# A change to a kernel

A Trainium2 kernel in raw Bass. Each change is traced through the code before it is run; then its result is given, and at the end why.

## The kernel

This version passes the check below. Parts that the changes do not touch are left out, as marked.

~~~python
from contextlib import ExitStack
import numpy as np
import concourse.bass as bass
from concourse import mybir
F32 = mybir.dt.float32
F16 = mybir.dt.float16
I32 = mybir.dt.int32
ALU = mybir.AluOpType
ACT = mybir.ActivationFunctionType
AX_X = mybir.AxisListType.X
NB, NT, NG = 4, 8, 4
T = NB * NT
N = NB * NT * NG
# ... lines 14 to 20 stand in the diff
TINY = 1e-30
EXPONENT = 0x7F800000
def where(n):
    return n // (NG * NT), n // NG % NT, n % NG
JBASE = [0]
for _n in range(N):
    JBASE.append(JBASE[-1] + where(_n)[1] + 1)
def quarter(n, q):
# ... lines 29 to 41 stand in the diff
    off, w = (128 if i == 4 else 0), 128 * (i + 1)
    cut = min(512 - off, w)
    return off, [(0, cut)] + ([(cut, w)] if w > cut else [])
# ... lines 45 to 48 left out
        self.eng, self.met = eng, {}
    def wait_ge(self, sem, value):
        if value > self.met.get(id(sem), 0):
            self.eng.wait_ge(sem, value)
            self.met[id(sem)] = value
class Memory:
    def __init__(self, ctx, nc):
# ... lines 56 to 67 left out
        self.mask = own("mask", [128, 1024])
        self.rope = own("rope", [128, NT, 2, 64])
        self.WM = own("WM", [128, NG, WIN], F16)
        self.WO = own("WO", [128, NG, 2, 2048], F16)
        self.K = own("K", [128, 4, 2048], F16)
# ... lines 73 to 76 left out
        self.wfh = own("wfh", [128, 4, 512], F16)
        self.wfl = own("wfl", [128, 4, 512], F16)
        self.X = own("X", [128, XSLOTS, 512])
# ... lines 80 to 84 left out
        self.junk = own("junk", [128, 192])
# ... lines 86 to 88 left out
        self.P = own("P", [128, 4, 1024])
        self.F = own("F", [128, FSLOTS, 2048], F16)
        self.FT = own("FT", [128, RING * 1024], F16)
        self.Q = own("Q", [128, 2, 12, 128], F16)
        self.QS = own("QS", [128, 2, 1536], F16)
        self.R1 = own("R1", [128, 4, 64])
        self.R2 = own("R2", [128, 4, 64])
        self.YH = own("YH", [128, 2, 512], F16)
        self.YL = own("YL", [128, 2, 512], F16)
# ... lines 98 to 104 stand in the diff
        self.ua = over("ua", "P", 0, [128, 2048])
        self.ub = over("ub", "P", 2048, [128, 2048])
        self.pa = over("pa", "F", 0, [128, 4, 256])
# ... lines 108 to 118 stand in the diff
        def bit(name, shape, dt=F32):
            nonlocal at
            t = over(name, "small", at, shape, dt)
# ... lines 122 to 141 left out
        self.G = bit("G", [128, 16])
        self.B = bit("B", [128, 8])
        self.bits = bit("bits", [128, 8])
        self.AL = bit("AL", [128, 8])
        self.IV = bit("IV", [128, 8])
        self.sq = bit("sq", [128, 2])
        self.sqp = bit("sqp", [128, 2])
        self.fsc = bit("fsc", [128, 1])
# ... lines 150 to 154 left out
        self.pS, self.pY = banks[0:2], [banks[2][:, 0:512], banks[2][:, 512:1024]]
        self.pU, self.pO = banks[3][:, 0:512], banks[3][:, 512:1024]
        self.pW = [banks[0][:, 0:512], banks[0][:, 512:1024], banks[1][:, 0:512], banks[1][:, 512:1024]]
    def over(self, name, base, at, shape, dt=F32):
        return self.nc.alloc_sbuf_tensor_at(name, shape, dt, offset=self.place[base] + 4 * at)
class Sems:
    def __init__(self, ctx, nc):
        def sem(name):
            return ctx.enter_context(nc.semaphore(name))
# ... lines 164 to 166 left out
        self.ld_ffn, self.ld_rope = sem("ld_ffn"), sem("ld_rope")
        self.ld_ua, self.ld_pe, self.ld_kv, self.ld_wo = sem("ld_ua"), sem("ld_pe"), sem("ld_kv"), sems("ld_wo", 4)
        self.ld_x, self.st_o, self.xt_in = sems("ld_x", XSLOTS), sem("st_o"), sem("xt_in")
        self.c_in, self.k_in, self.v_in = sem("c_in"), sem("k_in"), sem("v_in")
        self.const, self.wqs, self.nwq = sem("const"), sem("wqs"), sem("nwq")
        self.wd_sq, self.f_sq, self.q_sq, self.o_sq, self.kp_sq = (
# ... lines 173 to 179 stand in the diff
        self.xn, self.xh, self.xl, self.xg, self.xq = sem("xn"), sem("xh"), sem("xl"), sem("xg"), sem("xq")
        self.dm, self.fm, self.cr, self.od, self.ss = sem("dm"), sem("fm"), sem("cr"), sem("od"), sem("ss")
        self.ch, self.cl, self.k0, self.kr, self.kp, self.kh, self.kl = (
            sem("ch"), sem("cl"), sem("k0"), sem("kr"), sem("kp"), sem("kh"), sem("kl"))
        self.kvs, self.wt, self.we, self.wk, self.wm, self.wom = (
            sem("kvs"), sem("wt"), sem("we"), sem("wk"), sem("wm"), sem("wom"))
        self.wph, self.wpl, self.wrh, self.wrl, self.woh, self.wol = (
            sem("wph"), sem("wpl"), sem("wrh"), sem("wrl"), sem("woh"), sem("wol"))
        self.upe, self.up, self.ropeq, self.ropea = sem("upe"), sem("up"), sem("ropeq"), sem("ropea")
        self.qh, self.ql, self.ph, self.pl, self.q_in = sem("qh"), sem("ql"), sem("ph"), sem("pl"), sems("q_in", 2)
        self.s, self.mk, self.ex, self.sm, self.rc, self.fh, self.fl = (
# ... lines 191 to 209 stand in the diff
        self.downs = self.ffns = 0
    def down(self, t, bank):
# ... lines 212 to 217 left out
        for c in range(4):
            hi, lo = m.XT[:, c, :], m.XT[:, 4 + c, :]
# ... lines 220 to 224 left out
    def ffn(self, t, bank):
# ... lines 226 to 236 left out
class TensorQueries:
    def __init__(self, e, m, s):
        self.e, self.m, self.s = e, m, s
    def up(self, n):
# ... lines 241 to 243 left out
        W = m.WM[:, g, :]
# ... lines 245 to 248 left out
        e.eng.matmul(m.pU, hb, W[:, WMB:WMB + 512], start=False, stop=False)
        e.eng.matmul(m.pU, lb, W[:, WMB:WMB + 512], start=False, stop=True).then_inc(s.up, 1)
    def up_pe(self, n):
# ... lines 252 to 258 stand in the diff
        W, o = m.WM[:, g, :], m.pU[:, 0:256]
        hq, hb, lq, lb = (m.C[:, t % 2, k, :] for k in range(4))
        e.eng.matmul(o, hq, W[:, WQA:WQA + 256], start=True, stop=False)
# ... lines 262 to 264 left out
        e.eng.matmul(o, lb, W[:, WQB:WQB + 256], start=False, stop=True).then_inc(s.upe, 1)
def tensor_prologue(e, m, s, tiles, queries):
    ident = m.ident[:, :]
# ... lines 268 to 338 stand in the diff
        u = 4 * n + h
        off, cuts = score_cuts(i)
        base = key_slot(NT * b) * 128
        Q = m.Q[:, n % 2, :, :]
# ... lines 343 to 348 left out
        for lo, hi in cuts:
            o, keys = m.pS[u % 2][:, off + lo:off + hi], slice(base + lo, base + hi)
# ... lines 351 to 367 left out
        at = FT_AT[n] * 1024
        ft = m.FT[:, at:at + 1024 * (i + 1)].rearrange("p (h c q) -> p h c q", h=4, q=128)
        hi, lo = ft[:, :, j, :], ft[:, :, i + 1 + j, :]
# ... lines 371 to 380 left out
        W = m.WO[:, g, :, :]
# ... lines 382 to 414 left out
    def copy(self, dst, src, scale=1.0):
        return self.e.eng.activation(dst, src, ACT.Copy, scale=scale)
    def root(self, dst, src, eps, done, t):
        e, m = self.e, self.m
        e.eng.activation(dst, src, ACT.Ln, bias=m.eps[:, eps:eps + 1]).then_inc(done, 1)
        e.wait_ge(done, 2 * t + 1)
        e.eng.activation(dst, dst, ACT.Exp, scale=-0.5).then_inc(done, 1)
    def ln_root(self, t):
        e, m, s = self.e, self.m, self.s
        e.wait_ge(s.bn, t + 1)
        e.wait_ge(s.const, 4)
        self.root(m.SM[:, 2:3], m.MV[:, 1:2], 0, s.lnr, t)
    def rms_root(self, t):
        e, m, s = self.e, self.m, self.s
        e.wait_ge(s.ss, 3 * (t + 1))
        if t:
            e.wait_ge(s.cl, t)
            e.wait_ge(s.k0, t)
        self.root(m.RM[:, 2, :], m.SS[:, :], 1, s.rmr, t)
    def norm(self, t):
        e, m, s = self.e, self.m, self.s
        e.wait_ge(s.ln, t + 1)
        if t:
            e.wait_ge(s.xl, t)
            e.wait_ge(s.xq, t)
        e.eng.activation(m.XN[:, :], m.X[:, t % XSLOTS, :], ACT.Identity, bias=m.NM[:, :],
                         scale=m.SM[:, 4:5]).then_inc(s.xn, 1)
    def x_hi(self, t):
        e, m, s = self.e, self.m, self.s
        e.wait_ge(s.xn, t + 1)
        if t:
            e.wait_ge(s.xt_in, 16 * t)
        self.copy(m.XS[:, 0, :], m.XN[:, :]).then_inc(s.xh, 1)
    def down_out(self, t, bank):
        e, m, s = self.e, self.m, self.s
        e.wait_ge(s.dm, t + 1)
        if t:
            e.wait_ge(s.cl, t)
        self.copy(m.CR[:, :], bank[:, 0:384], m.IV[:, 0:1]).then_inc(s.cr, 1)
# ... lines 454 to 458 left out
        for j, (lo, hi) in enumerate(((0, 192), (192, 320), (320, 384))):
# ... lines 460 to 463 left out
    def parts_hi(self, t):
        e, m, s = self.e, self.m, self.s
        e.wait_ge(s.rms, t + 1)
        if t:
            e.wait_ge(s.c_in, 16 * t)
            e.wait_ge(s.k_in, 16 * t)
            e.wait_ge(s.v_in, 16 * t)
        self.copy(m.CC[:, 0, 0, 0:192], m.CR[:, 0:192], m.RM[:, 4, 0:1])
        self.copy(m.CC[:, 1, 0, 0:128], m.CR[:, 192:320], m.RM[:, 4, 1:2]).then_inc(s.ch, 1)
class ScalarQueries:
    def __init__(self, e, m, s):
        self.e, self.m, self.s = e, m, s
    def queries_hi(self, n):
        e, m, s = self.e, self.m, self.s
        e.wait_ge(s.up, n + 1)
        if n >= 2:
            e.wait_ge(s.q_in[n % 2], 16 * (n // 2))
        e.eng.activation(m.QS[:, n % 2, 0:512], m.pU, ACT.Copy).then_inc(s.qh, 1)
    def rotated_hi(self, n):
        e, m, s = self.e, self.m, self.s
        e.wait_ge(s.ropea, n + 1)
        if n >= 2:
            e.wait_ge(s.q_in[n % 2], 16 * (n // 2))
        e.eng.activation(m.QS[:, n % 2, 1024:1536].rearrange("p (h a d) -> p h a d", h=4, a=2)[:, :, 0, :],
                         m.R1[:, :, :], ACT.Copy).then_inc(s.ph, 1)
# ... lines 489 to 523 stand in the diff
        copy(m.WM[:, :, WQA:WQA + 256], m.pa[:, :, :], m.sqp[:, 0:1]).then_inc(s.wrh, 1)
        copy(m.WM[0:64, :, WQB:WQB + 256], m.pbw[0:64, :, :], m.sqp[0:64, 1:2]).then_inc(s.wrh, 1)
        copy(m.tmq[64:128, :, :], m.pbw[64:128, :, :], m.sqp[64:128, 1:2]).then_inc(s.wrh, 1)
    def outputs_out(o):
# ... lines 528 to 534 stand in the diff
    e.eng.dma_start(m.wq[:, 0:1], qn[0:128, :]).then_inc(s.ld_norm, 16)
    e.eng.dma_start(m.wq[0:64, 1:2], qn[128:192, :]).then_inc(s.ld_norm, 16)
    e.eng.dma_start(m.wq[64:128, 1:2], qn[128:192, :]).then_inc(s.ld_norm, 16)
    e.eng.dma_start(m.wkv[:, :], A["kv_norm"].rearrange("(n a) -> n a", a=1)).then_inc(s.ld_norm, 16)
# ... lines 539 to 544 left out
    tiles.x_hi(0)
    e.wait_ge(s.ld_down, 48)
# ... lines 547 to 606 stand in the diff
    def exponent(u):
        w = 128 * (where(u // 4)[1] + 1)
# ... lines 609 to 622 left out
    def load_x(t):
        if t >= XSLOTS:
            e.wait_ge(s.st_o, 16 * (t - XSLOTS + 1))
        e.eng.dma_start(m.X[:, t % XSLOTS, :], A["x"][t // NT, t % NT * 128:t % NT * 128 + 128, :]).then_inc(
            s.ld_x[t % XSLOTS], 16)
# ... lines 628 to 639 left out
    for n in range(N):
        t, g = divmod(n, NG)
        for q in range(4):
# ... lines 643 to 649 left out
            if u <= 4 * N:
                scaled_hi(u - 1)
# ... lines 652 to 662 stand in the diff
            if t and t + LEAD - 1 < T:
                if (g, q) == (0, 0):
# ... lines 665 to 688 left out
        self.link(e.eng.scalar_tensor_tensor(out=v[3], in0=v[2], scalar=-0.5, in1=v[2], op0=ALU.mult, op1=ALU.mult))
# ... lines 690 to 692 left out
        e.eng.scalar_tensor_tensor(out=v[4], in0=v[0], scalar=1.5, in1=v[2], op0=ALU.add, op1=ALU.mult).then_inc(done, 1)
    def stats(self, t):
        e, m, s = self.e, self.m, self.s
        e.wait_ge(s.ld_x[t % XSLOTS], 16 * (t // XSLOTS + 1))
        self.link(e.eng.bn_stats(m.ST[:, :], m.X[:, t % XSLOTS, :]))
        self.settle()
        if t:
            e.wait_ge(s.xn, t)
        e.eng.bn_aggr(m.MV[:, :], m.ST[:, :]).then_inc(s.bn, 1)
    def ln(self, t):
        e, m, s = self.e, self.m, self.s
        e.wait_ge(s.bn, t + 1)
        if t:
            e.wait_ge(s.xn, t)
        self.rsqrt([m.SM[:, k:k + 1] for k in range(5)], m.MV[:, 1:2], LN_EPS, (s.lnr, 2 * t + 2), s.rs)
        e.wait_ge(s.rs, t + 1)
        e.eng.scalar_tensor_tensor(out=m.NM[:, :], in0=m.MV[:, 0:1], scalar=-1.0, in1=m.SM[:, 4:5],
                                   op0=ALU.mult, op1=ALU.mult).then_inc(s.ln, 1)
# ... lines 711 to 719 left out
        e.eng.scalar_tensor_tensor(out=m.XS[:, 2, :], in0=m.XN[:, :], scalar=-0.33, in1=m.XG[:, :],
                                   op0=ALU.is_lt, op1=ALU.subtract).then_inc(s.xq, 1)
    def rms(self, t):
        e, m, s = self.e, self.m, self.s
        e.wait_ge(s.ss, 3 * (t + 1))
        if t:
            e.wait_ge(s.ch, t)
            e.wait_ge(s.cl, t)
        self.rsqrt([m.RM[:, k, :] for k in range(5)], m.SS[:, :], RMS_EPS, (s.rmr, 2 * t + 2), s.rms)
# ... lines 729 to 738 left out
        e.eng.scalar_tensor_tensor(out=m.KR[:, 0, :], in0=m.CR[:, 320:384], scalar=r[2], in1=m.nwk[:, :],
                                   op0=ALU.mult, op1=ALU.mult).then_inc(s.k0, 1)
        e.wait_ge(s.ch, t + 1)
        e.eng.scalar_tensor_tensor(out=m.CC[:, 0, 1, 0:192], in0=m.CR[:, 0:192], scalar=r[0],
                                   in1=m.CC[:, 0, 0, 0:192], op0=ALU.mult, op1=ALU.subtract)
        e.eng.scalar_tensor_tensor(out=m.CC[:, 1, 1, 0:128], in0=m.CR[:, 192:320], scalar=r[1],
                                   in1=m.CC[:, 1, 0, 0:128], op0=ALU.mult, op1=ALU.subtract).then_inc(s.cl, 1)
    def ffn_out(self, t, bank):
        e, m, s = self.e, self.m, self.s
        e.wait_ge(s.fm, t + 1)
        e.wait_ge(s.xn, t + 1)
        X = m.X[:, t % XSLOTS, :]
        e.eng.scalar_tensor_tensor(out=X, in0=bank, scalar=m.IV[:, 2:3], in1=X,
                                   op0=ALU.mult, op1=ALU.add).then_inc(s.od, 1)
# ... lines 753 to 758 left out
        src = m.pU[:, 0:256].rearrange("p (h d) -> p h d", h=4)
# ... lines 760 to 767 left out
    def queries_lo(self, n):
        e, m, s = self.e, self.m, self.s
        e.wait_ge(s.qh, n + 1)
        e.eng.tensor_tensor(m.QS[:, n % 2, 512:1024], m.pU, m.QS[:, n % 2, 0:512], ALU.subtract).then_inc(s.ql, 1)
def vector_prologue(e, m, s, tiles, queries):
    link, settle = tiles.link, tiles.settle
    def powers(dst, src):
        link(e.eng.tensor_tensor(m.B[:, dst], src, m.goal[:, dst], ALU.mult))
        settle()
        link(e.eng.tensor_tensor(m.AL[:, dst].bitcast(I32), m.B[:, dst].bitcast(I32), m.bits[:, dst].bitcast(I32),
                                 ALU.bitwise_and))
        settle()
        link(e.eng.reciprocal(m.IV[:, dst], m.AL[:, dst]))
        settle()
    def half(dst, src):
# ... lines 783 to 793 left out
    def lower(out, src, scale, hi, done):
        e.eng.scalar_tensor_tensor(out=out, in0=src, scalar=scale, in1=hi, op0=ALU.mult,
# ... lines 796 to 831 stand in the diff
    e.eng.tensor_scalar(m.wq[:, :], m.wq[:, :], SCALE, None, ALU.mult).then_inc(s.wqs, 1)
# ... lines 833 to 839 stand in the diff
    powers(slice(0, 2), m.G[:, 0:2])
    e.eng.tensor_scalar(m.nwk[:, :], m.nwk[:, :], m.AL[:, 1:2], None, ALU.mult).then_inc(s.nwq, 1)
    e.wait_ge(s.nwq, 1)
    e.eng.tensor_scalar(m.neg[:, :], m.IV[:, 0:1], -1.0, None, ALU.mult).then_inc(s.scale, 1)
    e.wait_ge(s.wdh, 1)
# ... lines 845 to 867 stand in the diff
    link(e.eng.tensor_copy(m.B[:, 4:5], m.G[:, 5:6]))
    link(e.eng.tensor_tensor(m.B[:, 5:6], m.G[:, 6:7], m.G[:, 7:8], ALU.add))
# ... lines 870 to 876 left out
    link(e.eng.scalar_tensor_tensor(out=m.G[:, 12:13], in0=m.B[:, 7:8], scalar=2.5 / 14, in1=m.B[:, 6:7],
                                    op0=ALU.mult, op1=ALU.add))
# ... lines 879 to 883 left out
    e.wait_ge(s.scale, 1)
    link(e.eng.tensor_scalar(m.neg[:, :], m.IV[:, 3:4], -1.0, None, ALU.mult))
# ... lines 886 to 908 stand in the diff
    half(m.G[:, 11:12], m.B[:, 4:5])
    link(e.eng.tensor_tensor(m.G[:, 14:15], m.G[:, 9:10], m.G[:, 11:12], ALU.mult))
# ... lines 911 to 923 stand in the diff
        w = 128 * (i + 1)
        off, _ = score_cuts(i)
# ... lines 926 to 930 left out
        e.eng.tensor_tensor_reduce(out=m.P[:, u % 4, 0:w], in0=m.pS[u % 2][:, off:off + w], in1=m.mask[:, 1024 - w:1024],
                                   scale=m.neg[:, :], scalar=3.0e38, op0=ALU.add, op1=ALU.min,
# ... lines 933 to 941 left out
        e.eng.scalar_tensor_tensor(out=m.F[:, u % FSLOTS, w:2 * w], in0=m.P[:, u % 4, 0:w],
                                   scalar=m.rc[:, u % 8:u % 8 + 1], in1=m.F[:, u % FSLOTS, 0:w],
                                   op0=ALU.mult, op1=ALU.subtract).then_inc(s.fl, 1)
    def values_lo(n):
        e.wait_ge(s.yh, n + 1)
        e.eng.scalar_tensor_tensor(out=m.YL[:, n % 2, :], in0=m.pY[n % 2], scalar=2.0 ** -4, in1=m.YH[:, n % 2, :],
                                   op0=ALU.mult, op1=ALU.subtract).then_inc(s.yl, 1)
    def accumulate(t):
        X = m.X[:, t % XSLOTS, :]
        e.wait_ge(s.c, NG * (t + 1))
        e.wait_ge(s.od, t + 1)
        e.eng.scalar_tensor_tensor(out=X, in0=m.pO, scalar=m.invo[:, :], in1=X,
                                   op0=ALU.mult, op1=ALU.add).then_inc(s.acc, 1)
# ... lines 955 to 964 left out
            scaled_lo(u - 2)
    for n in range(N):
# ... lines 967 to 972 stand in the diff
                inverse(u - 1)
            if q == 0:
                if t and g == 1:
                    accumulate(t - 1)
                if n:
# ... lines 978 to 994 stand in the diff
                    tiles.rms(t + LEAD - 1)
                elif (g, q) == (0, 2):
# ... lines 997 to 1001 left out
class PoolTiles:
    def __init__(self, e, m, s):
        self.e, self.m, self.s = e, m, s
    def x_lo(self, t):
        e, m, s = self.e, self.m, self.s
        e.wait_ge(s.xh, t + 1)
        e.eng.tensor_tensor(m.XS[:, 1, :], m.XN[:, :], m.XS[:, 0, :], ALU.subtract).then_inc(s.xl, 1)
    def rotate_keys(self, t):
# ... lines 1010 to 1022 left out
        hi, lo = (m.CC[:, 1, a, 128:256].rearrange("p (a n) -> p a n", a=2) for a in range(2))
# ... lines 1024 to 1029 left out
class PoolQueries:
    def __init__(self, e, m, s):
        self.e, self.m, self.s = e, m, s
    def rotated(self, n):
        e, m, s = self.e, self.m, self.s
        e.wait_ge(s.ropeq, n + 1)
        e.eng.tensor_tensor(m.R1[:, :, :], m.R1[:, :, :], m.R2[:, :, :], ALU.add).then_inc(s.ropea, 1)
    def rotated_lo(self, n):
        e, m, s = self.e, self.m, self.s
        e.wait_ge(s.ph, n + 1)
        qs = m.QS[:, n % 2, 1024:1536].rearrange("p (h a d) -> p h a d", h=4, a=2)
        e.eng.tensor_tensor(qs[:, :, 1, :], m.R1[:, :, :], qs[:, :, 0, :], ALU.subtract).then_inc(s.pl, 1)
def gpsimd_prologue(e, m, s, tiles, queries):
# ... lines 1043 to 1046 left out
    e.eng.memset(m.goal[:, 0:8], 2.0 ** 15).then_inc(s.const, 1)
    e.wait_ge(s.const, 5)
    e.eng.memset(m.goal[:, 1:2], 16.0).then_inc(s.const, 1)
    e.eng.memset(m.goal[:, 3:4], 2.0 ** 15 / 14).then_inc(s.const, 1)
# ... lines 1051 to 1068 stand in the diff
        if u >= 8:
            e.wait_ge(s.rc, u - 7)
        e.eng.tensor_scalar(m.sn[:, u % 8:u % 8 + 1], m.sm[:, u % 8:u % 8 + 1], 2.0 ** -15, None,
                            ALU.mult).then_inc(s.sm, 1)
    for u in range(4 * AHEAD - 1):
        scale_sum(u)
    for n in range(N):
        t, g = divmod(n, NG)
        for q in range(4):
            u = 4 * (n + AHEAD) + q
            if u <= 4 * N:
                scale_sum(u - 1)
            if n + 2 * AHEAD < N:
                if q == 1:
# ... lines 1083 to 1094 stand in the diff
        self.e, self.m, self.s = e, m, s
    def turn_x(self, t):
        e, m, s = self.e, self.m, self.s
        e.wait_ge(s.xh, t + 1)
        e.wait_ge(s.xl, t + 1)
        e.wait_ge(s.xq, t + 1)
        if t:
            e.wait_ge(s.dm, t)
            e.wait_ge(s.fm, t)
        e.eng.dma_start_transpose(out=m.XT[:, :, :], in_=m.XS[:, :, :].rearrange("p a n -> p (a n)")).then_inc(s.xt_in, 16)
    def keep(self, t):
        e, m, s = self.e, self.m, self.s
        b, at = t // NT, key_slot(t)
# ... lines 1108 to 1117 left out
        e.eng.dma_start_transpose(out=m.C[:, t % 2, :, :], in_=m.CC[:, 0, :, :].rearrange("p a n -> p (a n)")).then_inc(
            s.c_in, 16)
        e.eng.dma_start_transpose(out=m.K[:, :, at * 128:at * 128 + 128],
                                  in_=m.CC[:, 1, :, :].rearrange("p a n -> p (a n)")).then_inc(s.k_in, 16)
        e.eng.dma_start(m.V[:, at, :, :], m.CC[:, 1, :, 0:128]).then_inc(s.v_in, 16)
def sync_prologue(e, m, s, A, tiles):
    wo_v = A["Wo"].rearrange("(h v) n -> v h n", v=128)
    def load_x(t):
        e.eng.dma_start(m.X[:, t, :], A["x"][t // NT, t % NT * 128:t % NT * 128 + 128, :]).then_inc(s.ld_x[t], 16)
    load_x(0)
    for lo, n, w in ((0, 192, "Wq_down"), (192, 128, "Wkv_down"), (320, 64, "Wk_pe")):
# ... lines 1129 to 1154 stand in the diff
        e.wait_ge(s.ql, n + 1)
        e.wait_ge(s.ph, n + 1)
# ... lines 1157 to 1159 left out
        e.eng.dma_start_transpose(out=m.Q[:, n % 2, :, :], in_=m.QS[:, n % 2, :]).then_inc(s.q_in[n % 2], 16)
    def turn_probabilities(u):
        n, h = divmod(u, 4)
        w = 128 * (where(n)[1] + 1)
        at = FT_AT[n] * 1024 + h * 2 * w
        e.wait_ge(s.fh, u + 1)
        e.wait_ge(s.fl, u + 1)
        if FT_OVER[n] is not None:
# ... lines 1168 to 1177 stand in the diff
    for u in range(4 * AHEAD - 2):
        turn_probabilities(u)
    for n in range(N):
        t, g = divmod(n, NG)
        for q in range(4):
            u = 4 * (n + AHEAD) + q
            if u <= 4 * N + 1:
# ... lines 1185 to 1191 stand in the diff
def build(nc, A, out):
    with ExitStack() as ctx:
        m, s = Memory(ctx, nc), Sems(ctx, nc)
        with nc.Block() as block:
# ... lines 1196 to 1202 left out
            def _(eng):
                e = Engine(eng)
                tiles, queries = PoolTiles(e, m, s), PoolQueries(e, m, s)
# ... lines 1206 to 1233 left out
    rope = np.stack([np.concatenate([cos, cos], 1), np.concatenate([-sin, sin], 1)], 1).astype(np.float32)
    k = np.arange(128)
    mask = np.where(k[None, :] > k[:, None], np.float32(-3.0e38), np.float32(0)).astype(np.float32)
# ... lines 1237 to 1252 left out
~~~

## The check

Each version is built for the chip and then run in the instruction-level simulator with its race detector on. The run must end, and the outputs must be finite and agree with the reference within bounds. A version can fail by a data race, a semaphore race, a deadlock, NaN or inf, wrong values, a read of memory that it has not written, or a refusal by the build. The simulator fills memory that was never written with NaN and refuses most reads of bytes that still belong to an earlier tile.

## Change 1, to the kernel above

~~~diff
--- before.py
+++ after.py
@@ -14,7 +14,7 @@
 AHI, BHI, ALO, BLO = range(4)
 WMA, WMB, WQA, WQB, WIN = 0, 1024, 1536, 2048, 2304
 FSLOTS, RING, AHEAD = 4, 16, 2
-LEAD, XSLOTS, NF, NW = 3, 5, 4, 24
+LEAD, XSLOTS = 3, 5
 SCALE = float(192) ** -0.5
 LN_EPS = 1e-5
 RMS_EPS = 1e-6
@@ -29,13 +29,14 @@
     k = where(n)[1] + 1
     return range(-(-k * q // 4), -(-k * (q + 1) // 4))
 def turned_places():
-    at, over, x = [], [], 0
+    at, over = [], []
     for n in range(N):
         k = where(n)[1] + 1
-        x = x if x + k <= RING else 0
+        def last(x):
+            return max((p for p in range(n) if at[p] < x + k and x < at[p] + where(p)[1] + 1), default=-1)
+        x = min((0, RING - k, *range(RING - k + 1)), key=last)
+        over.append(last(x) if last(x) >= 0 else None)
         at.append(x)
-        over.append(max((p for p in range(n) if at[p] < x + k and x < at[p] + where(p)[1] + 1), default=None))
-        x += k
     return at, over
 FT_AT, FT_OVER = turned_places()
 def score_cuts(i):
@@ -98,7 +99,7 @@
         self.small = own("small", [128, 512])
         over = self.over
         self.wd = over("wd", "WM", 1152, [128, 4, 384])
-        self.tern = over("tern", "WO", 0, [128, 2, 512])
+        self.tern = over("tern", "WO", 0, [128, 4, 512], F16)
         self.fw = over("fw", "WO", 2048, [128, 4, 512])
         self.fr = over("fr", "WO", 4096, [128, 4, 512])
         self.tv = over("tv", "V", 1024, [128, NG, 256])
@@ -108,11 +109,12 @@
         self.pbw = over("pbw", "F", 1024, [128, 4, 256])
         self.kv = over("kv", "F", 2048, [128, 2, 1024])
         self.wo = over("wo", "FT", 0, [128, 16, 512])
-        self.tq = over("tq", "Q", 0, [128, 1024])
-        self.tk = over("tk", "Q", 1024, [128, 256])
+        self.tq = [[over(f"tq{j}{x}", "K", 1024 * (2 * j + x) + 512, [128, 512]) for x in range(2)] for j in range(2)]
+        self.tk = [over(f"tk{j}", "X", 2048 + 256 * j, [128, 256]) for j in range(2)]
         self.JK = over("JK", "QS", 0, [128, 2048], F16)
+        self.JO = over("JO", "P", 0, [128, 2048], F16)
         self.tmq = over("tmq", "QS", 1024, [128, 4, 256], F16)
-        self.tmp = over("tmp", "R1", 0, [128, 512], F16)
+        self.tmp = over("tmp", "YL", 0, [128, 512], F16)
         self.ident = over("ident", "YH", 0, [128, 128])
         self.ones = over("ones", "YH", 128, [128, 128])
         at = 0
@@ -173,7 +175,7 @@
             sem("wd_sq"), sem("f_sq"), sem("q_sq"), sem("o_sq"), sem("kp_sq"))
         self.norms, self.scale, self.sc, self.sco = sem("norms"), sem("scale"), sem("sc"), sem("sco")
         self.wdh, self.wdl = sem("wdh"), sem("wdl")
-        self.tern_v, self.tern_p, self.tern = sem("tern_v"), sem("tern_p"), sem("tern")
+        self.tern = sem("tern")
         self.ft, self.wfh, self.wfl = sem("ft"), sem("wfh"), sem("wfl")
         self.st, self.bn, self.ln, self.rms = sem("st"), sem("bn"), sem("ln"), sem("rms")
         self.lnr, self.rmr, self.rs = sem("lnr"), sem("rmr"), sem("rs")
@@ -191,19 +193,23 @@
             sem("s"), sem("mk"), sem("ex"), sem("sm"), sem("rc"), sem("fh"), sem("fl"))
         self.ft_in = sems("ft_in", FSLOTS)
         self.pv, self.yh, self.yl, self.c, self.acc = sem("pv"), sem("yh"), sem("yl"), sem("c"), sem("acc")
-def fold_bank(m, z):
-    return m.pW[z % 4]
-def fold_free(s, z):
-    if z < NF:
-        return s.wfl, z + 1
-    if z >= NW:
-        return s.wol, z - NW + 1
-    k, x = divmod(z - NF, 5)
-    if x < 2:
-        return s.we, 2 * k + x + 1
-    if x == 2:
-        return s.wk, k + 1
-    return s.wpl, 2 * k + x - 2
+def fold_order():
+    turns, products = [[(k, x) for x in range(3)] for k in range(NG)], [[(k, 3), (k, 4)] for k in range(NG)]
+    order = turns[0] + turns[1] + products[0] + [("f", c) for c in range(4)] + turns[2] + products[1]
+    return order + turns[3] + products[2] + products[3] + [("o", o) for o in range(16)]
+FOLDS = fold_order()
+FOLD_NO = {u: z for z, u in enumerate(FOLDS)}
+def fold_bank(m, *user):
+    return m.pW[FOLD_NO[user] % 4]
+def fold_ready(s, *user):
+    k, x = FOLDS[max(FOLD_NO[user] - 4, 0)]
+    if FOLD_NO[user] < 4:
+        return s.const, 1
+    if k == "f":
+        return s.wfl, x + 1
+    if k == "o":
+        return s.wol, x + 1
+    return ((s.we, 2 * k + x + 1), (s.we, 2 * k + x + 1), (s.wk, k + 1), (s.wpl, 2 * k + x - 2), (s.wpl, 2 * k + x - 2))[x]
 class TensorTiles:
     def __init__(self, e, m, s):
         self.e, self.m, self.s = e, m, s
@@ -252,7 +258,7 @@
         e, m, s = self.e, self.m, self.s
         t, g = divmod(n, NG)
         e.wait_ge(s.c_in, 16 * (t + 1))
-        e.wait_ge(s.wpl, 2 * NG)
+        e.wait_ge(s.wpl, 2 * min(n + 1, NG))
         e.wait_ge(s.wrl, 2)
         if n:
             e.wait_ge(s.ql, n)
@@ -268,71 +274,82 @@
     def sums(lo, hi):
         e.eng.matmul(m.pO[:, lo:hi], m.ones[:, :], m.SQ[:, lo:hi], start=True, stop=True).then_inc(s.norms, 1)
     def turn_f(c):
-        e.wait_ge(s.tern, 4)
+        e.wait_ge(s.tern, 3)
+        e.wait_ge(*fold_ready(s, "f", c))
+        bank = fold_bank(m, "f", c)
         for o in range(4):
-            op = e.eng.transpose(fold_bank(m, c)[:, o * 128:o * 128 + 128], m.fr[:, o, c * 128:c * 128 + 128], ident)
+            op = e.eng.transpose(bank[:, o * 128:o * 128 + 128], m.fr[:, o, c * 128:c * 128 + 128], ident)
         op.then_inc(s.ft, 1)
     def turn_w(k, x, srcs):
-        z = NF + 5 * k + x
-        e.wait_ge(*fold_free(s, z - 4))
+        e.wait_ge(*fold_ready(s, k, x))
+        bank = fold_bank(m, k, x)
         for j in range(4):
-            op = e.eng.transpose(fold_bank(m, z)[:, j * 128:j * 128 + 128], srcs[j], ident)
+            op = e.eng.transpose(bank[:, j * 128:j * 128 + 128], srcs[j], ident)
         op.then_inc(s.wt, 1)
-    def products(k, x):
-        z = NF + 5 * k + x
-        e.wait_ge(*fold_free(s, z - 4))
-        e.wait_ge(s.we, 2 * k + x - 2)
-        e.wait_ge(s.wk, k + 1)
-        bank = fold_bank(m, z)
-        off = 512 * (x - 3)
-        for h in range(4):
-            op = e.eng.matmul(bank[:, h * 128:h * 128 + 128], m.tq[:, off + h * 128:off + h * 128 + 128],
-                              m.tk[:, (h // 2) * 128:(h // 2) * 128 + 128], start=True, stop=True)
-        op.then_inc(s.wm, 1)
-    def fold(k):
+    def turns(k):
         e.wait_ge(s.ld_ua, 48)
         turn_w(k, 0, [m.ua[:, 512 * k + h * 128:512 * k + h * 128 + 128] for h in range(4)])
         turn_w(k, 1, [m.ub[:, 512 * k + h * 128:512 * k + h * 128 + 128] for h in range(4)])
         e.wait_ge(s.kvs, 1)
         turn_w(k, 2, [m.kv[:, a, 256 * k + h * 128:256 * k + h * 128 + 128] for a in range(2) for h in range(2)])
-        products(k, 3)
-        products(k, 4)
+    def products(k):
+        e.wait_ge(s.wk, k + 1)
+        for x in range(2):
+            e.wait_ge(*fold_ready(s, k, 3 + x))
+            e.wait_ge(s.we, 2 * k + x + 1)
+            bank = fold_bank(m, k, 3 + x)
+            for h in range(4):
+                op = e.eng.matmul(bank[:, h * 128:h * 128 + 128], m.tq[k % 2][x][:, h * 128:h * 128 + 128],
+                                  m.tk[k % 2][:, (h // 2) * 128:(h // 2) * 128 + 128], start=True, stop=True)
+            op.then_inc(s.wm, 1)
     def outputs(o):
         k, h = divmod(o, 4)
-        e.wait_ge(*fold_free(s, NW + o - 4))
+        e.wait_ge(*fold_ready(s, "o", o))
         e.wait_ge(s.ld_wo[k], 16)
         at = (h // 2) * 128
-        e.eng.matmul(fold_bank(m, NW + o), m.tv[:, k, at:at + 128], m.wo[:, o, :], start=True, stop=True).then_inc(s.wom, 1)
+        e.eng.matmul(fold_bank(m, "o", o), m.tv[:, k, at:at + 128], m.wo[:, o, :], start=True, stop=True).then_inc(s.wom, 1)
     e.wait_ge(s.ld_ident, 16)
     e.wait_ge(s.const, 2)
     e.wait_ge(s.wd_sq, 1)
     e.wait_ge(s.kp_sq, 1)
     sums(0, 2)
     tiles.down(0, m.pY[0])
+    turns(0)
+    turns(1)
+    e.wait_ge(s.q_sq, 5)
+    e.wait_ge(s.scale, 1)
+    sums(3, 8)
+    products(0)
     e.wait_ge(s.f_sq, 1)
+    e.wait_ge(s.sc, 1)
     sums(2, 3)
     for c in range(4):
         turn_f(c)
+    queries.up_pe(0)
+    queries.up(0)
+    turns(2)
+    products(1)
     tiles.ffn(0, m.pY[1])
-    e.wait_ge(s.q_sq, 5)
-    sums(3, 8)
+    queries.up_pe(1)
+    queries.up(1)
+    turns(3)
+    products(2)
     tiles.down(1, m.pY[0])
+    queries.up_pe(2)
+    queries.up(2)
     tiles.ffn(1, m.pY[1])
-    fold(0)
-    fold(1)
+    products(3)
+    queries.up_pe(3)
+    queries.up(3)
+    e.wait_ge(s.o_sq, 4)
+    e.wait_ge(s.scale, 2)
+    sums(8, 12)
+    for o in range(8):
+        outputs(o)
     tiles.down(2, m.pY[0])
+    for o in range(8, 16):
+        outputs(o)
     tiles.ffn(2, m.pY[1])
-    fold(2)
-    fold(3)
-    e.wait_ge(s.o_sq, 4)
-    sums(8, 12)
-    for n in range(2 * AHEAD):
-        queries.up_pe(n)
-        outputs(4 * n)
-        outputs(4 * n + 1)
-        queries.up(n)
-        outputs(4 * n + 2)
-        outputs(4 * n + 3)
 def tensor_attention(e, m, s, tiles, queries):
     def score(n, h):
         b, i, g = where(n)
@@ -489,35 +506,35 @@
 def scalar_prologue(e, m, s, A, tiles, queries):
     copy = tiles.copy
     squared = 0
-    def square(src, col, done, p=128, scale=1.0):
+    def square(src, col, done, p=128, scale=1.0, junk=m.JK):
         nonlocal squared
         if squared:
             e.wait_ge(*squared)
         w = 1
         for k in src.shape[1:]:
             w *= k
-        dst = m.JK[0:p, 0:w]
+        dst = junk[0:p, 0:w]
         if len(src.shape) == 3:
             dst = dst.rearrange("p (a n) -> p a n", a=src.shape[1])
         e.eng.activation(dst, src, ACT.Square, scale=scale, accum_out=m.SQ[0:p, col:col + 1]).then_inc(done[0], 1)
         squared = done
-    def fold_out(k):
-        W = m.WM[:, k, :]
-        z = NF + 5 * k
+    def turned(k):
         for x in range(2):
             e.wait_ge(s.wt, 3 * k + x + 1)
-            if k:
-                e.wait_ge(s.wm, 2 * k - 1 + x)
-            copy(m.tq[:, 512 * x:512 * x + 512], fold_bank(m, z + x)).then_inc(s.we, 1)
+            if k >= 2:
+                e.wait_ge(s.wm, 2 * k - 3 + x)
+            copy(m.tq[k % 2][x][:, :], fold_bank(m, k, x)).then_inc(s.we, 1)
+    def products_out(k):
+        W = m.WM[:, k, :]
         e.wait_ge(s.sc, 1)
         e.wait_ge(s.wdl, 1)
         e.wait_ge(s.wm, 2 * k + 1)
-        copy(W[:, WMA:WMA + 512], fold_bank(m, z + 3), m.sq[:, 0:1]).then_inc(s.wph, 1)
+        copy(W[:, WMA:WMA + 512], fold_bank(m, k, 3), m.sq[:, 0:1]).then_inc(s.wph, 1)
         e.wait_ge(s.wm, 2 * k + 2)
-        copy(W[0:64, WMB:WMB + 512], fold_bank(m, z + 4)[0:64, :], m.sq[0:64, 1:2]).then_inc(s.wph, 1)
+        copy(W[0:64, WMB:WMB + 512], fold_bank(m, k, 4)[0:64, :], m.sq[0:64, 1:2]).then_inc(s.wph, 1)
         if k:
             e.wait_ge(s.wpl, 2 * k)
-        copy(m.tmp[64:128, :], fold_bank(m, z + 4)[64:128, :], m.sq[64:128, 1:2]).then_inc(s.wph, 1)
+        copy(m.tmp[64:128, :], fold_bank(m, k, 4)[64:128, :], m.sq[64:128, 1:2]).then_inc(s.wph, 1)
     def rotary_out():
         e.wait_ge(s.ld_pe, 48)
         e.wait_ge(s.sc, 1)
@@ -528,7 +545,12 @@
         k, h = divmod(o, 4)
         e.wait_ge(s.sco, 1)
         e.wait_ge(s.wom, o + 1)
-        copy(m.WO[:, k, 0, 512 * h:512 * h + 512], fold_bank(m, NW + o), m.AL[:, 4:5]).then_inc(s.woh, 1)
+        copy(m.WO[:, k, 0, 512 * h:512 * h + 512], fold_bank(m, "o", o), m.AL[:, 4:5]).then_inc(s.woh, 1)
+    def output_squares(lo, hi):
+        e.wait_ge(s.wt, 3 * NG)
+        for c in range(lo, hi):
+            e.wait_ge(s.ld_wo[c], 16)
+            square(m.wo[:, 4 * c:4 * c + 4, :], 8 + c, (s.o_sq, c + 1), junk=m.JO)
     e.eng.preload_act_table_set("natural_log_exp_and_others")
     e.eng.dma_start(m.ident[:, :], A["ident"]).then_inc(s.ld_ident, 16)
     qn = A["q_norm"].rearrange("(n a) -> n a", a=1)
@@ -547,60 +569,62 @@
     square(m.wd[:, :, :], 0, (s.wd_sq, 1))
     e.wait_ge(s.scale, 1)
     copy(m.wdh[:, :, :], m.wd[:, :, :], m.AL[:, 0:1]).then_inc(s.wdh, 1)
-    e.wait_ge(s.tern, 4)
-    square(m.fr[:, :, :], 2, (s.f_sq, 1))
-    tiles.down_out(0, m.pY[0])
-    tiles.squares(0)
-    tiles.rms_root(0)
-    e.wait_ge(s.scale, 2)
-    for c in range(4):
-        e.wait_ge(s.ft, c + 1)
-        copy(m.wfh[:, c, :], fold_bank(m, c), m.fsc[:, :]).then_inc(s.wfh, 1)
-    tiles.parts_hi(0)
-    tiles.ln_root(1)
-    tiles.norm(1)
-    tiles.x_hi(1)
     e.wait_ge(s.wqs, 1)
     e.wait_ge(s.ld_ua, 48)
     square(m.ua[:, :], 3, (s.q_sq, 1), scale=m.wq[:, 0:1])
     square(m.ub[0:64, :], 4, (s.q_sq, 2), p=64, scale=m.wq[0:64, 1:2])
+    tiles.down_out(0, m.pY[0])
+    tiles.squares(0)
+    tiles.rms_root(0)
+    turned(0)
     e.wait_ge(s.ld_pe, 48)
     square(m.pa[:, :, :], 6, (s.q_sq, 3), scale=m.wq[:, 0:1])
     square(m.pbw[0:64, :, :], 7, (s.q_sq, 4), p=64, scale=m.wq[0:64, 1:2])
+    tiles.parts_hi(0)
     e.wait_ge(s.kvs, 1)
     square(m.kv[:, :, :], 5, (s.q_sq, 5))
+    turned(1)
+    e.wait_ge(s.tern, 3)
+    square(m.fr[:, :, :], 2, (s.f_sq, 1))
+    products_out(0)
+    rotary_out()
+    e.wait_ge(s.scale, 2)
+    for c in range(4):
+        e.wait_ge(s.ft, c + 1)
+        copy(m.wfh[:, c, :], fold_bank(m, "f", c), m.fsc[:, :]).then_inc(s.wfh, 1)
+    queries.rotated_hi(0)
+    queries.queries_hi(0)
+    turned(2)
+    products_out(1)
+    tiles.ln_root(1)
+    tiles.norm(1)
+    tiles.x_hi(1)
+    queries.rotated_hi(1)
+    queries.queries_hi(1)
+    turned(3)
+    products_out(2)
+    output_squares(0, 2)
     tiles.down_out(1, m.pY[0])
     tiles.squares(1)
     tiles.rms_root(1)
+    queries.rotated_hi(2)
+    queries.queries_hi(2)
+    products_out(3)
     tiles.parts_hi(1)
-    fold_out(0)
+    output_squares(2, 4)
+    queries.rotated_hi(3)
+    queries.queries_hi(3)
     tiles.ln_root(2)
     tiles.norm(2)
     tiles.x_hi(2)
-    rotary_out()
-    fold_out(1)
+    for o in range(8):
+        outputs_out(o)
     tiles.down_out(2, m.pY[0])
     tiles.squares(2)
     tiles.rms_root(2)
-    for c in range(2):
-        e.wait_ge(s.ld_wo[c], 16)
-        square(m.wo[:, 4 * c:4 * c + 4, :], 8 + c, (s.o_sq, c + 1))
+    for o in range(8, 16):
+        outputs_out(o)
     tiles.parts_hi(2)
-    fold_out(2)
-    for c in range(2, 4):
-        e.wait_ge(s.ld_wo[c], 16)
-        square(m.wo[:, 4 * c:4 * c + 4, :], 8 + c, (s.o_sq, c + 1))
-    fold_out(3)
-    e.wait_ge(s.wfl, 4)
-    e.wait_ge(s.wrl, 2)
-    e.wait_ge(s.o_sq, 4)
-    for n in range(2 * AHEAD):
-        queries.rotated_hi(n)
-        outputs_out(4 * n)
-        outputs_out(4 * n + 1)
-        queries.queries_hi(n)
-        outputs_out(4 * n + 2)
-        outputs_out(4 * n + 3)
 def scalar_attention(e, m, s, A, out, tiles, queries):
     def copy(dst, src, scale=1.0):
         return e.eng.activation(dst, src, ACT.Copy, scale=scale)
@@ -652,11 +676,11 @@
             if q == 2 and n + 2 * AHEAD < N:
                 queries.rotated_hi(n + 2 * AHEAD)
             if t + LEAD < T:
-                if (g, q) == (1, 1):
+                if (g, q) == (1, 0):
                     tiles.ln_root(t + LEAD)
+                elif (g, q) == (1, 2):
+                    tiles.norm(t + LEAD)
                 elif (g, q) == (1, 3):
-                    tiles.norm(t + LEAD)
-                elif (g, q) == (2, 0):
                     tiles.x_hi(t + LEAD)
                 elif (g, q) == (3, 2):
                     tiles.down_out(t + LEAD, m.pY[(n + 1) % 2])
@@ -796,36 +820,30 @@
                                    op1=ALU.subtract).then_inc(done, 1)
     def feed_forward():
         e.wait_ge(s.ld_ffn, 32)
-        for c in range(4):
-            if c >= 2:
-                e.wait_ge(s.tern_p, c - 1)
-            e.eng.tensor_scalar(m.tern[:, c % 2, :], m.fw[:, c, :], -0.2, -0.6, ALU.is_lt, ALU.mult).then_inc(s.tern_v, 1)
-            e.wait_ge(s.tern_v, 2 * c + 1)
-            e.eng.tensor_scalar(m.fw[:, c, :], m.fw[:, c, :], 0.2, 0.6, ALU.is_gt, ALU.mult).then_inc(s.tern_v, 1)
-            if c:
-                e.wait_ge(s.tern_p, c)
-                e.wait_ge(s.tern_v, 2 * c)
-                e.eng.tensor_tensor(m.fr[:, c - 1, :], m.fr[:, c - 1, :], m.fw[:, c - 1, :], ALU.add).then_inc(s.tern, 1)
-        e.wait_ge(s.tern_p, 4)
-        e.wait_ge(s.tern_v, 8)
-        e.eng.tensor_tensor(m.fr[:, 3, :], m.fr[:, 3, :], m.fw[:, 3, :], ALU.add).then_inc(s.tern, 1)
-    def fold_lo(k):
+        e.eng.tensor_scalar(m.tern[:, :, :], m.fw[:, :, :], -0.2, None, ALU.is_lt).then_inc(s.tern, 1)
+        e.wait_ge(s.tern, 1)
+        e.eng.scalar_tensor_tensor(out=m.fw[:, :, :], in0=m.fw[:, :, :], scalar=0.2, in1=m.tern[:, :, :],
+                                   op0=ALU.is_gt, op1=ALU.subtract).then_inc(s.tern, 1)
+        e.wait_ge(s.tern, 2)
+        e.eng.scalar_tensor_tensor(out=m.fr[:, :, :], in0=m.fw[:, :, :], scalar=0.6, in1=m.fr[:, :, :],
+                                   op0=ALU.mult, op1=ALU.add).then_inc(s.tern, 1)
+    def turned(k):
+        e.wait_ge(s.wt, 3 * k + 3)
+        if k >= 2:
+            e.wait_ge(s.wm, 2 * k - 2)
+        e.eng.tensor_copy(m.tk[k % 2][:, :], fold_bank(m, k, 2)[:, 0:256])
+        e.eng.tensor_copy(m.tv[:, k, :], fold_bank(m, k, 2)[:, 256:512]).then_inc(s.wk, 1)
+    def products_lo(k):
         W = m.WM[:, k, :]
-        z = NF + 5 * k
-        e.wait_ge(s.wt, 3 * k + 3)
-        if k:
-            e.wait_ge(s.wm, 2 * k)
-        e.eng.tensor_copy(m.tk[:, :], fold_bank(m, z + 2)[:, 0:256])
-        e.eng.tensor_copy(m.tv[:, k, :], fold_bank(m, z + 2)[:, 256:512]).then_inc(s.wk, 1)
         e.wait_ge(s.wph, 3 * k + 1)
-        lower(W[:, WMA + 512:WMA + 1024], fold_bank(m, z + 3), m.sq[:, 0:1], W[:, WMA:WMA + 512], s.wpl)
+        lower(W[:, WMA + 512:WMA + 1024], fold_bank(m, k, 3), m.sq[:, 0:1], W[:, WMA:WMA + 512], s.wpl)
         e.wait_ge(s.wph, 3 * k + 3)
-        lower(W[64:128, WMB:WMB + 512], fold_bank(m, z + 4)[64:128, :], m.sq[64:128, 1:2], m.tmp[64:128, :], s.wpl)
+        lower(W[64:128, WMB:WMB + 512], fold_bank(m, k, 4)[64:128, :], m.sq[64:128, 1:2], m.tmp[64:128, :], s.wpl)
     def outputs_lo(o):
         k, h = divmod(o, 4)
         W = m.WO[:, k, :, 512 * h:512 * h + 512]
         e.wait_ge(s.woh, o + 1)
-        lower(W[:, 1, :], fold_bank(m, NW + o), m.AL[:, 4:5], W[:, 0, :], s.wol)
+        lower(W[:, 1, :], fold_bank(m, "o", o), m.AL[:, 4:5], W[:, 0, :], s.wol)
     tiles.stats(0)
     tiles.ln(0)
     e.wait_ge(s.ld_norm, 96)
@@ -833,7 +851,6 @@
     e.wait_ge(s.const, 1)
     e.eng.tensor_tensor(m.SQ[0:64, 1:2], m.SQ[0:64, 13:14], m.SQ[0:64, 13:14], ALU.mult).then_inc(s.kp_sq, 1)
     tiles.x_signs(0)
-    tiles.stats(1)
     e.wait_ge(s.norms, 1)
     e.wait_ge(s.const, 8)
     half(m.G[:, 0:2], m.pO[:, 0:2])
@@ -845,23 +862,13 @@
     e.eng.scalar_tensor_tensor(out=m.wdl[:, :, :], in0=m.wd[:, :, :], scalar=m.AL[:, 0:1], in1=m.wdh[:, :, :],
                                op0=ALU.mult, op1=ALU.subtract).then_inc(s.wdl, 1)
     feed_forward()
-    tiles.rms(0)
-    e.wait_ge(s.norms, 2)
-    half(m.G[:, 2:3], m.pO[:, 2:3])
-    powers(slice(2, 3), m.G[:, 2:3])
-    e.eng.tensor_scalar(m.fsc[:, :], m.AL[:, 2:3], -0.5, None, ALU.mult).then_inc(s.scale, 1)
-    e.wait_ge(s.scale, 2)
-    for c in range(4):
-        e.wait_ge(s.wfh, c + 1)
-        e.eng.scalar_tensor_tensor(out=m.wfl[:, c, :], in0=fold_bank(m, c), scalar=m.fsc[:, :], in1=m.wfh[:, c, :],
-                                   op0=ALU.mult, op1=ALU.subtract).then_inc(s.wfl, 1)
-    tiles.parts_lo(0)
-    tiles.ln(1)
-    tiles.x_signs(1)
-    tiles.ffn_out(0, m.pY[1])
     e.wait_ge(s.ld_kv, 16)
     e.eng.tensor_scalar(m.kv[:, :, :], m.kv[:, :, :], m.wkv[:, :], None, ALU.mult).then_inc(s.kvs, 1)
-    e.wait_ge(s.norms, 3)
+    tiles.rms(0)
+    tiles.parts_lo(0)
+    turned(0)
+    turned(1)
+    e.wait_ge(s.norms, 2)
     link(e.eng.tensor_copy(m.G[:, 3:8], m.pO[:, 3:8]))
     settle()
     link(e.eng.tensor_tensor(m.B[:, 3:4], m.G[:, 3:4], m.G[:, 4:5], ALU.add))
@@ -886,23 +893,43 @@
     settle()
     e.eng.tensor_scalar(m.sqp[:, :], m.sq[:, :], m.IV[:, 1:2], None, ALU.mult).then_inc(s.sc, 1)
     e.wait_ge(s.sc, 1)
-    tiles.rms(1)
-    tiles.ffn_out(1, m.pY[1])
-    tiles.parts_lo(1)
-    fold_lo(0)
-    tiles.stats(2)
-    tiles.ln(2)
-    tiles.x_signs(2)
+    products_lo(0)
+    e.wait_ge(s.norms, 3)
+    half(m.G[:, 2:3], m.pO[:, 2:3])
+    powers(slice(2, 3), m.G[:, 2:3])
+    e.eng.tensor_scalar(m.fsc[:, :], m.AL[:, 2:3], -0.5, None, ALU.mult).then_inc(s.scale, 1)
+    e.wait_ge(s.scale, 2)
     e.wait_ge(s.wrh, 1)
     lower(m.WM[:, :, WQA + 256:WQA + 512], m.pa[:, :, :], m.sqp[:, 0:1], m.WM[:, :, WQA:WQA + 256], s.wrl)
     e.wait_ge(s.wrh, 3)
     lower(m.WM[64:128, :, WQB:WQB + 256], m.pbw[64:128, :, :], m.sqp[64:128, 1:2], m.tmq[64:128, :, :], s.wrl)
-    fold_lo(1)
-    tiles.rms(2)
-    tiles.ffn_out(2, m.pY[1])
-    tiles.parts_lo(2)
-    fold_lo(2)
-    fold_lo(3)
+    for c in range(4):
+        e.wait_ge(s.wfh, c + 1)
+        e.eng.scalar_tensor_tensor(out=m.wfl[:, c, :], in0=fold_bank(m, "f", c), scalar=m.fsc[:, :], in1=m.wfh[:, c, :],
+                                   op0=ALU.mult, op1=ALU.subtract).then_inc(s.wfl, 1)
+    queries.rotate(0)
+    queries.queries_lo(0)
+    turned(2)
+    products_lo(1)
+    tiles.ffn_out(0, m.pY[1])
+    tiles.stats(1)
+    tiles.ln(1)
+    tiles.x_signs(1)
+    queries.rotate(1)
+    queries.queries_lo(1)
+    turned(3)
+    products_lo(2)
+    tiles.rms(1)
+    queries.rotate(2)
+    queries.queries_lo(2)
+    products_lo(3)
+    tiles.ffn_out(1, m.pY[1])
+    tiles.parts_lo(1)
+    queries.rotate(3)
+    queries.queries_lo(3)
+    tiles.stats(2)
+    tiles.ln(2)
+    tiles.x_signs(2)
     e.wait_ge(s.norms, 4)
     link(e.eng.tensor_reduce(m.B[:, 4:5], m.pO[:, 8:12], AX_X, ALU.max))
     settle()
@@ -911,13 +938,13 @@
     settle()
     powers(slice(4, 5), m.G[:, 14:15])
     e.eng.tensor_scalar(m.invo[:, :], m.IV[:, 4:5], 2.0 ** -11, None, ALU.mult).then_inc(s.sco, 1)
-    for n in range(2 * AHEAD):
-        queries.rotate(n)
-        outputs_lo(4 * n)
-        outputs_lo(4 * n + 1)
-        queries.queries_lo(n)
-        outputs_lo(4 * n + 2)
-        outputs_lo(4 * n + 3)
+    for o in range(8):
+        outputs_lo(o)
+    tiles.rms(2)
+    for o in range(8, 16):
+        outputs_lo(o)
+    tiles.ffn_out(2, m.pY[1])
+    tiles.parts_lo(2)
 def vector_attention(e, m, s, tiles, queries):
     def maximum(u):
         i = where(u // 4)[1]
@@ -967,6 +994,8 @@
         t, g = divmod(n, NG)
         for q in range(4):
             u = 4 * (n + AHEAD) + q
+            if q == 1 and n + 2 * AHEAD < N:
+                queries.rotate(n + 2 * AHEAD)
             if u < 4 * N:
                 maximum(u)
             if u <= 4 * N:
@@ -978,17 +1007,14 @@
                     values_lo(n - 1)
             if u <= 4 * N + 1:
                 scaled_lo(u - 2)
-            if n + 2 * AHEAD < N:
-                if q == 1:
-                    queries.rotate(n + 2 * AHEAD)
-                elif q == 3:
-                    queries.queries_lo(n + 2 * AHEAD)
+            if q == 3 and n + 2 * AHEAD < N:
+                queries.queries_lo(n + 2 * AHEAD)
             if t + LEAD < T:
-                if (g, q) == (1, 0):
+                if (g, q) == (0, 3):
                     tiles.stats(t + LEAD)
-                elif (g, q) == (1, 2):
+                elif (g, q) == (1, 1):
                     tiles.ln(t + LEAD)
-                elif (g, q) == (2, 1):
+                elif (g, q) == (2, 0):
                     tiles.x_signs(t + LEAD)
             if t and t + LEAD - 1 < T:
                 if (g, q) == (0, 1):
@@ -1051,18 +1077,22 @@
     e.eng.memset(m.bits[:, :].bitcast(I32), EXPONENT).then_inc(s.const, 1)
     tiles.x_lo(0)
     e.eng.memset(m.mask[:, 0:896], 0.0).then_inc(s.const, 1)
-    e.wait_ge(s.ld_ffn, 32)
-    for c in range(4):
-        e.wait_ge(s.tern_v, 2 * c + 1)
-        e.eng.tensor_tensor(m.fr[:, c, :], m.fr[:, c, :], m.tern[:, c % 2, :], ALU.add).then_inc(s.tern_p, 1)
-    for t in range(LEAD):
-        if t:
-            tiles.x_lo(t)
-        tiles.rotate_keys(t)
-        tiles.keys(t)
-    for n in range(2 * AHEAD):
-        queries.rotated(n)
-        queries.rotated_lo(n)
+    tiles.rotate_keys(0)
+    tiles.keys(0)
+    queries.rotated(0)
+    queries.rotated_lo(0)
+    tiles.x_lo(1)
+    queries.rotated(1)
+    queries.rotated_lo(1)
+    queries.rotated(2)
+    queries.rotated_lo(2)
+    tiles.rotate_keys(1)
+    tiles.keys(1)
+    queries.rotated(3)
+    queries.rotated_lo(3)
+    tiles.x_lo(2)
+    tiles.rotate_keys(2)
+    tiles.keys(2)
 def gpsimd_attention(e, m, s, tiles, queries):
     def scale_sum(u):
         e.wait_ge(s.ex, u + 1)
@@ -1083,12 +1113,12 @@
                     queries.rotated(n + 2 * AHEAD)
                 elif q == 2:
                     queries.rotated_lo(n + 2 * AHEAD)
-            if (g, q) == (2, 0) and t + LEAD < T:
+            if (g, q) == (1, 3) and t + LEAD < T:
                 tiles.x_lo(t + LEAD)
             if t and t + LEAD - 1 < T:
                 if (g, q) == (1, 0):
                     tiles.rotate_keys(t + LEAD - 1)
-                elif (g, q) == (1, 3):
+                elif (g, q) == (1, 2):
                     tiles.keys(t + LEAD - 1)
 class SyncTiles:
     def __init__(self, e, m, s):
@@ -1129,26 +1159,23 @@
         e.eng.dma_start(m.wd[:, :, lo:lo + n], A[w].rearrange("(c p) n -> p c n", p=128)).then_inc(s.ld_down, 16)
     e.eng.dma_start(m.fw[:, :, :], A["weight"].rearrange("(c p) n -> p c n", p=128)).then_inc(s.ld_ffn, 16)
     e.eng.dma_start(m.fr[:, :, :], A["rram"].rearrange("(c p) n -> p c n", p=128)).then_inc(s.ld_ffn, 16)
-    load_x(1)
-    e.eng.dma_start(m.rope[:, :, :, :], A["rope"].rearrange("(n p) a d -> p n a d", p=128)).then_inc(s.ld_rope, 16)
-    e.eng.dma_start(m.mask[:, 896:1024], A["mask"]).then_inc(s.ld_rope, 16)
+    tiles.turn_x(0)
     e.eng.dma_start(m.ua[:, :], A["Wq_up"][0:128, :]).then_inc(s.ld_ua, 16)
     e.eng.dma_start(m.ub[0:64, :], A["Wq_up"][128:192, :]).then_inc(s.ld_ua, 16)
     e.eng.dma_start(m.ub[64:128, :], A["Wq_up"][128:192, :]).then_inc(s.ld_ua, 16)
+    e.eng.dma_start(m.rope[:, :, :, :], A["rope"].rearrange("(n p) a d -> p n a d", p=128)).then_inc(s.ld_rope, 16)
+    e.eng.dma_start(m.mask[:, 896:1024], A["mask"]).then_inc(s.ld_rope, 16)
+    e.eng.dma_start(m.kv[:, :, :], A["Wkv_up"].rearrange("p (a n) -> p a n", a=2)).then_inc(s.ld_kv, 16)
     pe_v = A["Wq_pe"].rearrange("p (g n) -> p g n", g=4)
     e.eng.dma_start(m.pa[:, :, :], pe_v[0:128, :, :]).then_inc(s.ld_pe, 16)
     e.eng.dma_start(m.pbw[0:64, :, :], pe_v[128:192, :, :]).then_inc(s.ld_pe, 16)
     e.eng.dma_start(m.pbw[64:128, :, :], pe_v[128:192, :, :]).then_inc(s.ld_pe, 16)
-    e.eng.dma_start(m.kv[:, :, :], A["Wkv_up"].rearrange("p (a n) -> p a n", a=2)).then_inc(s.ld_kv, 16)
-    tiles.turn_x(0)
+    load_x(1)
     load_x(2)
     for c in range(4):
         e.eng.dma_start(m.wo[:, 4 * c:4 * c + 4, :], wo_v[:, 4 * c:4 * c + 4, :]).then_inc(s.ld_wo[c], 16)
     load_x(3)
     tiles.keep(0)
-    tiles.turn_x(1)
-    tiles.keep(1)
-    tiles.turn_x(2)
 def sync_attention(e, m, s, tiles):
     def turn_queries(n):
         e.wait_ge(s.qh, n + 1)
@@ -1168,10 +1195,11 @@
             e.wait_ge(s.pv, JBASE[FT_OVER[n] + 1])
         e.eng.dma_start_transpose(out=m.FT[:, at:at + 2 * w].rearrange("p (c q) -> p c q", q=128),
                                   in_=m.F[:, u % FSLOTS, 0:2 * w]).then_inc(s.ft_in[u % FSLOTS], 16)
-    e.wait_ge(s.wm, 2 * NG)
-    e.wait_ge(s.o_sq, 4)
     turn_queries(0)
+    tiles.turn_x(1)
     turn_queries(1)
+    tiles.keep(1)
+    tiles.turn_x(2)
     tiles.keep(2)
     turn_queries(2)
     e.wait_ge(s.wom, 16)
@@ -1185,7 +1213,7 @@
                 turn_probabilities(u - 2)
             if q == 0 and n + AHEAD + 1 < N:
                 turn_queries(n + AHEAD + 1)
-            if (g, q) == (2, 2) and t + LEAD < T:
+            if (g, q) == (2, 1) and t + LEAD < T:
                 tiles.turn_x(t + LEAD)
             if (g, q) == (2, 0) and t and t + LEAD - 1 < T:
                 tiles.keep(t + LEAD - 1)
~~~

### Trace

1. Hunks in order.
- Constants: `NF`, `NW` go.
- `turned_places`: FT slot chosen by smallest `last(x)`.
- Memory: `tern` becomes fp16 `[128,4,512]` in WO; `tq` pairs go to K, `tk` pair to X, `JO` is new in P, `tmp` moves from R1 to YL.
- Sems: `tern_v`, `tern_p` go.
- Folding banks: `FOLDS`, `fold_bank`, `fold_ready`.
- `up_pe`: wait `wpl` becomes `2 * min(n + 1, NG)`.
- TensorE, ScalarE, VectorE, GpSimd and sync prologues: reordered, queries 0 to 3 pulled forward.
- Attention loops: `rotate`, `stats`, `ln`, `norm`, `x_hi`, `x_lo`, `x_signs`, `keys`, `turn_x` shift by a quarter or two.

2. Bytes of the moved overlays. K is 4 rows of 2048 fp16, or 1024 words each. `tq` starts at words 512, 1536, 2560, 3584, each 512 long, ending at 4096: the second half of every K row, columns 1024 to 2047. Prologue `keep` writes `at*128` for t = 0..2; the body of `key_slot` is left out, but sixteen 128-column slots and `key_slot(NT * b)` suggest slots 0 to 2, columns below 384. `tk` takes words 2048..2559, X slot 4; the prologue loads slots 0 to 3 only. The later `load_x` stands on the ScalarE queue, after `products_out(3)` waited `wm` 8, which follows every `tk` read.

3. Is `tmp` in YL safe? It occupies `YL[:, 0, :]`. `products_out(k)` waits `wpl` 2k before rewriting it; `values_lo(0)` is later on VectorE, its last reader, and VectorE's `settle` waits after `products_lo(3)` cover that read. R1 is therefore free for `rotate(0)`, which was the reason for the move.

4. QS is now written early. JK covers fp16 0..2047 and `tmq` 2048..3071. Could `queries_hi(0)` meet a JK square? The last JK square is `f_sq`; TensorE waits `f_sq` 1 before `up_pe(0)`, then `ropeq`, `ropea` lead to `rotated_hi(0)`. `tmq` is read by the second `wrl` op, ahead of `rotate(0)` on VectorE, and `rotated_hi(1)` comes after `ropea` 2. Both removed waits (`wrl`, `o_sq`) have this substitute. The output squares use JO instead, words 0..1023 of P, over `ua`; `e.wait_ge(s.wt, 3 * NG)` follows all `ua` transposes.

5. Folding banks by number: turns 0 and 1 are z 0..5, products 0 are 6,7, f are 8..11, turns 2 are 12..14, products 1 are 15,16, turns 3 are 17..19, products 2 and 3 are 20..23, outputs 24..39.
- z=4 waits `we` 1; z=6 waits `wk` 1; z=7 follows (1,0), `we` 3; z=10 follows (0,3), `wpl` 1; z=12 waits `wfl` 1.
- z=19 follows (1,3), `wpl` 3; z=23 waits `wk` 4; z=24..27 wait `wpl` 5..8; z=28 waits `wol` 1; z=39 waits `wol` 12.
Each is the last reader of that bank: `wpl` comes after `wph` of the same product. The code's TensorE calls run in exactly this order.

6. tq reuse: `turned(2)` waits `wm` 1 and 2, `turned(3)` waits 3 and 4, matching products 0 and 1. VectorE waits `wm` 2k-2: 2 and 4. `products` waits `wk` k+1 and `we` 2k+x+1 before reading.

7. Sums share one bank, `pO`. `norms` goes (0,2)=1, (3,8)=2, (2,3)=3, (8,12)=4, and VectorE waits in that meaning. Bank collision between TensorE and VectorE: (3,8) waits `scale` 1, after the read of 0:2; (2,3) waits `sc` 1, after the copy of 3:8; (8,12) waits `scale` 2, after the read of 2:3. The Trainium skill's PSUM page counts two engines' accesses to the same bank and quadrant at once as a collision, even at disjoint columns, and these waits keep them apart.

8. Ternary step: `tern` = (fw < -0.2), fw = (fw > 0.2) - tern, fr = 0.6*fw + fr. Value is +0.6, -0.6 or 0 added, as before. `tern` is exact in fp16, occupies words 0..1023, clear of `fw` at 2048. Every step waits the previous. `turn_f` and the square wait `tern` 3. Operands are SBUF on all partitions, so starts agree.

9. Deadlock, first stretch. ScalarE `turned(0)` needs turns (0,0),(0,1) only. `parts_hi(0)` needs VectorE `rms(0)`, which precedes `parts_lo(0)`. (0,2) needs `kvs`, issued before `rms(0)`. `q_sq` 5 comes before `turned(1)`, and TensorE's `turns(1)` needs only `we` 1 and 2. `f_sq` precedes `products_out(0)`. No cycle there.

10. Middle stretch. `up_pe(0)` needs `c_in` 16 from `keep(0)`; the GpSimd order gives keys 0 before `rotated(0)`. `ffn(0)` follows `products(1)`; VectorE `products_lo(1)` precedes `ffn_out(0)`. `x_lo(1)` needs `x_hi(1)`, ahead of `rotated_hi(1)` on ScalarE. `turn_x(1)` needs `dm` 1, `fm` 1, and follows `turn_queries(0)`, whose inputs are ready. `down(1)` comes after `products(2)`. `rotated_hi(2)` needs `q_in[0]` 16 and `rotated_hi(3)` needs `q_in[1]` 16; both transposes stand before `keep(1)`. `keys(1)` needs `parts_lo(1)`, which needs `products_out(3)`, then `parts_hi(1)`; VectorE passes `products_lo(3)` first. It drains.

11. Tail: outputs 0..7, `down(2)`, 8..15, `ffn(2)`. ScalarE and VectorE match. `ffn_out(2)` now follows `outputs_lo(15)`, so does anything keep attention's values off `pY[1]` before it reads? Values need `ft_in`, which needs `fl` from VectorE, after `ffn_out(2)` in its order. Sync's `wom` 16 implies `o_sq` 4, so FT is free of `wo` readers.

12. `up_pe(n)` at n=0 waits `wpl` 2, covering WM group 0 high and low, since the low ones wait `wph` 3; `wrl` 2 covers all rotary columns. `wd` overlays groups 1 and 2 of WM: `products_out` waits `wdl` 1 and rotary writes follow it. The waits in `up` (lines 241-243) are left out.

13. FT placement by hand: n=0..3 at 0,15,1,2; n=4..7 at 3,5,7,9; n=8 at 11; n=12 at 12 over 8; n=16 at 0 over 14; n=18 at 5 over 15; n=22 at 10 over 20; n=24 at 9 over 22; n=28 at 8 over 26; n=29 at 0 over 27; n=32 at 15 over 30; n=38 at 0 over 31. In these, never closer than n-2, the distance full-size tiles need anyway. `last` takes the maximum overlapping tile, so `pv` covers every older reader.

14. Attention shifts: `stats` (0,3), `ln_root` (1,0), `ln` (1,1), `norm` (1,2), `x_hi`/`x_lo` (1,3), `x_signs` (2,0), `turn_x` (2,1): producers precede consumers. `rotate` before `maximum(u)` at q=1 needs `up_pe`; its position on TensorE is left out, but preceding scores can rest on `mk` of earlier u.

15. Weighing: no printed line shows a fault. The riskiest new accesses are the early QS writes over JK and `tmq`, closed by `e.wait_ge(s.f_sq, 1)` before `up_pe(0)` and by `wrl` preceding `rotate(0)`. Residual risk lies in left-out waits of `up`, `keep` and the G columns. The forecast is a pass.

Verdict before the run: it passes the check (chance of passing: 83 in 100).

### Result

The version passed the check. It also gave the right result on a Trainium2 chip.

## Why change 1 passed

A near version failed with a data race:

~~~text
PsumBankConflict: PSUM bank conflict (core 0): PE WRITE(bank3) and the earlier DVE READ(bank3) both use PSUM bank 7, partitions 0-31, and nothing orders them: the earlier instruction is DVE instruction #38 and engine PE is only synchronized with DVE instructions through #35.
Prior Instruction I-10354 : DVE TensorCopy wait:S[norms]>=2 out=[dt.float32@G_118_set+3:[[16, 128], [1, 5]]] in=[dt.float32@bank3_set+515:[[1024, 128], [1, 5]]]  update:S[st]++1
[cut]
~~~

From that version to this one (the hunks that bear on the fault; one other is left out):

~~~diff
--- before.py
+++ after.py
@@ -318,7 +318,9 @@
     turns(1)
     e.wait_ge(s.q_sq, 5)
+    e.wait_ge(s.scale, 1)
     sums(3, 8)
     products(0)
     e.wait_ge(s.f_sq, 1)
+    e.wait_ge(s.sc, 1)
     sums(2, 3)
     for c in range(4):
~~~

The easiest place to break is `pO`. `sums` writes four column ranges of one PSUM bank, and VectorE reads each range. The change moves `sums(3, 8)` ahead of `sums(2, 3)`; in the near version only `products(0)` and the `f_sq` wait stand between them.

In the near version that stretch waits on `wk` 1, `we` 3 and `f_sq` 1. VectorE signals `wk` 1 in `turned(0)`, before it copies `m.pO[:, 3:8]`, and `f_sq` rests on `tern` 3, earlier still. The message names that copy: a TensorCopy with `wait:S[norms]>=2` reading `bank3_set+515`, column 3 of `pO`. PE knew DVE only through #35, and the copy is #38. The message does not name the PE write, but the copy waits for `norms` 2, which `sums(3, 8)` raises, and the next write to `pO` in TensorE's order is `sums(2, 3)`.

Here `e.wait_ge(s.sc, 1)` precedes `sums(2, 3)`, and `sc` is raised after the copy. The other two added waits are already implied: `kvs` 1 follows the read of columns 0:2, and `wk` 3 follows the read of 2:3.

The deciding rule is the Trainium skill's PSUM page, and the message agrees: two engines may not touch one bank and quadrant unordered, even at disjoint columns.

The trace in hindsight. The forecast was right. Step 7 decided it: it pairs each `pO` write with the read before it and names `sc` 1, though step 15 ranks the QS overlay as riskier.

Step 1, "shift by a quarter or two": every call that changes quarter moves by exactly one, for example `x_hi` from (2,0) to (1,3); `rotate` stays in its quarter.

Step 4, "Both removed waits (`wrl`, `o_sq`)": ScalarE lost three, `wfl` 4 included, and sync lost `wm` 8 and `o_sq` 4.

The slots in step 13 and the bank numbers in step 5 recount correctly. Step 2's `key_slot` range and step 14's `mk` ordering rested on left-out lines or a guess. The pass settles these and the unseen waits of `up` and `keep` for the check.

To carry over. When a change reorders TensorE writes into a PSUM bank shared by column ranges, find for each write the last VectorE read of any column in that bank, and name the semaphore raised after that read which TensorE waits on first.
